# A change to a kernel

A Trainium2 kernel in raw Bass. Each change is traced through the code before it is run; then its result is given, and at the end why.

## The inputs

From the reference program:

~~~python
kernel_name = 'mk_recurrent_d2_jaxref_r8_963ed3'
~~~

The reference program's inputs, by name, type and shape:

~~~text
L0_attn_x: float32 [4, 1024, 128]
L0_attn_qkv_w: float32 [3072, 128]
L0_attn_out_w: float32 [128, 1024]
L0_attn_bias_p: float32 [16, 1, 1]
L0_attn_bias_a: float32 [16, 1, 1]
L0_attn_rope_freqs: float32 [32]
L0_ffn_attn_nw: float32 [128]
L0_ffn_attn_nb: float32 [128]
L0_ffn_wg: float32 [128, 8]
L0_ffn_inter_w: float32 [8, 128, 512]
L0_ffn_inter_b: float32 [8, 512]
L0_ffn_output_w: float32 [8, 512, 128]
L0_ffn_output_b: float32 [8, 128]
L0_ffn_res_inter_w: float32 [128, 512]
L0_ffn_res_inter_b: float32 [512]
L0_ffn_res_output_w: float32 [512, 128]
L0_ffn_res_output_b: float32 [128]
L0_ffn_res_coef: float32 [128, 2]
L1_attn_q_w: float32 [128, 128]
L1_attn_k_w: float32 [128, 128]
L1_attn_v_w: float32 [128, 128]
L1_attn_o_w: float32 [128, 128]
L1_attn_cs_w1: float32 [32, 128]
L1_attn_cs_b1: float32 [32]
L1_attn_cs_w2: float32 [16, 32]
L1_attn_cs_b2: float32 [16]
L1_attn_decay_params: float32 [16, 8]
L1_ffn_gate_W: float32 [8, 128]
L1_ffn_gate_b: float32 [8]
L1_ffn_wi_W: float32 [512, 128]
L1_ffn_wi_b: float32 [512]
L1_ffn_wo_W: float32 [128, 512]
L1_ffn_wo_b: float32 [128]
L1_ffn_lora_A: float32 [8, 4, 128]
L1_ffn_lora_B: float32 [8, 512, 4]
~~~

## The kernel

This version passes the check below. Parts that the changes do not touch are left out, as marked.

~~~python
from contextlib import ExitStack
import math
import concourse.bass as bass
from concourse import mybir
ALU = mybir.AluOpType
ACT = mybir.ActivationFunctionType
AX_X = mybir.AxisListType.X
F32 = mybir.dt.float32
BF16 = mybir.dt.bfloat16
I32 = mybir.dt.int32
U32 = mybir.dt.uint32
P = 128
B, S, D = 4, 1024, 128
NT = B * S // P
BT = S // P
H, DH = 16, 64
# ... lines 17 to 19 left out
CAP = B * S // E
SCALE = 1.0 / math.sqrt(DH)
ER = E * R
NZ = E + ER
NV = BT
RING = 4
DMA = 16
CH = 512
# ... lines 28 to 31 left out
TAB = 2 * S - P
FLEN = 2 * S
# ... lines 34 to 46 left out
def row_stats(v, ch, src, st, b, eps, sem_var):
# ... lines 48 to 53 left out
    n = slice(b * BT, b * BT + BT)
# ... lines 55 to 66 left out
def prepare(nc, K, io, sb, ps, sem):
# ... lines 68 to 91 left out
    hT = [sb(f"res_hidden_t{i}", [P, FT, CH]) for i in range(2)]
# ... lines 93 to 95 left out
    tp = [ps(f"prep_t{i}", [P, 2 * CH]) for i in range(2)]
    logit_bank, counts = ps("logit_ps", [P, CH]), ps("count_ps", [P, 2, NT, E])
    lps = logit_bank[:, 0:NT * (E + 2)].rearrange("p (t e) -> p t e", e=E + 2)
    pre, tot = counts[:, 0], counts[:, 1]
    op = [ps(f"res_out_ps{i}", [P, CH // P, D]) for i in range(2)]
    CT = CH // P
    NR = NT // CT
    X, XN, A, AT = K.XN, K.XN, K.SACC, sb("a_t", [P, B * S])
    vt = [sb(f"v_parts_a{i}", [P, H, 2, DH], BF16) for i in range(2)]
    v32 = [hT[0][:, c, :].rearrange("p (h d) -> p h d", d=DH) for c in range(2)]
# ... lines 106 to 108 left out
    vw = [(K.COS, K.SIN)[i // 2][:, i % 2, :].bitcast(BF16).rearrange("p (h a d) -> p h a d", a=2, d=DH) for i in range(4)]
    vb_ready, vb_hi, vb_lo, vb_wr = sem("vb_ready"), sem("vb_hi"), sem("vb_lo"), [sem(f"vb_wr{s}") for s in range(4)]
    vb_ps = [logit_bank[:].rearrange("p (h d) -> p h d", d=DH),
             counts[:].rearrange("p a t e -> p (a t e)").rearrange("p (h d) -> p h d", d=DH)]
    def v_tiles(n):
        return range(n - 1, n) if n >= 1 else range(0)
    def v_ps(c):
        return op[c][:].rearrange("p t d -> p (t d)").rearrange("p (h d) -> p h d", d=DH)
    def v_heads(c):
        return slice(c * H // 2, c * H // 2 + H // 2)
# ... lines 119 to 122 left out
    def hidden_ps(i):
        return tp[i // 2][:, i % 2 * CH:i % 2 * CH + CH]
# ... lines 125 to 130 left out
    with nc.Block() as block:
# ... lines 132 to 200 left out
        def _(v):
            ch = Chain(v, dve_own)
            def stats(b):
                n = slice(b * BT, b * BT + BT)
# ... lines 205 to 217 left out
            def affine(b):
                n = slice(b * BT, b * BT + BT)
# ... lines 220 to 279 left out
        def _(pe):
            def v_rows(t):
                pe.wait_ge(K.wv_in, DMA)
                pe.wait_ge(tr_out, turned_by("xn", t // BT))
                for c in range(2):
                    if t >= 1:
                        pe.wait_ge(va_taken, 2 * t + c - 1)
                    pe.matmul(op[c][:].rearrange("p t d -> p (t d)"), K.XNT[:, t * P:t * P + P],
                              K.wv[:, c * CH:c * CH + CH], start=True, stop=True).then_inc(va_ready, 1)
            pe.wait_ge(ident_ready, 1)
            def logits(b):
                pe.wait_ge(tr_out, turned_by("a", b))
                for t in range(b * BT, b * BT + BT):
                    mm = pe.matmul(lps[:, t, :], AT[:, t * P:t * P + P], wgc[:], start=True, stop=True)
                if b == B - 1:
                    mm.then_inc(logit_ready, 1)
            for n, (kind, b) in enumerate(turns):
# ... lines 297 to 300 left out
                for t in range(BT):
                    mm = pe.transpose(tp[n % 2][:, t * P:t * P + P], src[:, b * BT + t, :], K.ident[:])
                mm.then_inc(tr_ready, 1)
# ... lines 304 to 313 left out
            def hidden(j, i):
                if j >= 1:
                    pe.wait_ge(h_out, FT * (j - 1) + i + 1)
                pe.matmul(hidden_ps(i), w1r[:, i * P:i * P + P], AT[:, j * CH:j * CH + CH],
                          start=True, stop=True).then_inc(h_ready, 1)
            def out(j, i):
# ... lines 320 to 322 left out
                elif i == 0:
                    pe.wait_ge(va_taken, 2 * NV)
                pe.wait_ge(h_out, FT * j + i + 1)
                for c in range(CT):
                    mm = pe.matmul(op[s][:, c, :], hT[s][:, i, c * P:c * P + P], w2r[:, i, :],
                                   start=(i == 0 and c == 0), stop=(i == FT - 1), skip_group_check=True)
                if i == FT - 1:
                    mm.then_inc(o_ready, 1)
            def late(t):
                if t is None:
                    return
                for c in range(2):
                    if t >= 1:
                        pe.wait_ge(vb_lo, 2 * t + c - 1)
                    elif c == 0:
                        pe.wait_ge(idx_ready, 1)
                    pe.matmul(vb_ps[c].rearrange("p h d -> p (h d)"), K.XNT[:, (NV + t) * P:(NV + t + 1) * P],
                              K.wv[:, c * CH:c * CH + CH], start=True, stop=True).then_inc(vb_ready, 1)
# ... lines 341 to 364 left out
        def _(act):
# ... lines 366 to 383 left out
            for n, (kind, b) in enumerate(turns):
                dst = K.XNT if kind == "xn" else AT
                act.wait_ge(tr_ready, n + 1)
                rows = dst[:, b * S:b * S + S]
                act.copy(rows if kind == "a" else rows[:, ::-1], tp[n % 2][:]).then_inc(tr_out, 1)
# ... lines 389 to 419 left out
            for j in range(NR):
# ... lines 421 to 429 left out
                elif j < NR - 1:
# ... lines 431 to 448 left out
def experts(nc, K, io, sb, ps, sem):
# ... lines 450 to 453 left out
    pos, ang, tn = sb("pos", [P, S]), sb("ang", [P, S]), sb("turns", [P, S])
# ... lines 455 to 468 left out
    hp = [ps(f"hid_ps{i}", [P, CH]) for i in range(4)]
    op = [ps(f"out_ps{i}", [P, CAP // P, D]) for i in range(2)]
    tp = [ps(f"dt_ps{i}", [P, CH]) for i in range(2)]
# ... lines 472 to 474 left out
    with nc.Block() as block:
        @block.sync
        def _(sp):
# ... lines 478 to 480 left out
            for i in range(P // (DH // 2)):
# ... lines 482 to 497 left out
        def _(g):
            g.iota(pos[:], pattern=[[1, S]], base=0, channel_multiplier=0,
                   allow_small_or_imprecise_dtypes=True).then_inc(pos_made, 1)
            g.iota(dist[:], pattern=[[1, FLEN]], base=-(S - 1), channel_multiplier=0,
# ... lines 502 to 505 left out
            for h in range(2):
                g.wait_ge(pos_made, 5 + h)
                g.memset(sign[h * DH:h * DH + DH // 2, :], -1.0).then_inc(pos_made, 1)
        @block.tensor
        def _(pe):
            def turn(e):
# ... lines 512 to 514 left out
                for c in range(CT):
                    mm = pe.transpose(tp[e % 2][:, c * P:c * P + P], dx[e % RING][:, c, :], K.ident[:])
                mm.then_inc(dt_ready, 1)
# ... lines 518 to 525 left out
            def out(e):
# ... lines 527 to 529 left out
                for i in range(FT):
                    pe.wait_ge(h_out, FT * e + i + 1)
                    for c in range(CT):
                        mm = pe.matmul(op[s][:, c, :], hT[s][:, i, c * P:c * P + P], w2[e % RING][:, i, :],
                                       start=(i == 0 and c == 0), stop=(i == FT - 1), skip_group_check=True)
                mm.then_inc(o_ready, 1)
# ... lines 536 to 562 left out
        def _(v):
# ... lines 564 to 569 left out
            def residual(b):
                n = slice(b * BT, b * BT + BT)
# ... lines 572 to 601 left out
            for e in range(E):
# ... lines 603 to 607 left out
                elif e == B:
# ... lines 609 to 616 left out
def project(nc, K, io, sb, ps, sem):
    qk_ready, pair, turned = sem("qk_ready"), sem("pair"), sem("rope_turned")
# ... lines 619 to 622 left out
    t1 = [sb(f"rope_cos{i}", [P, 2, CH]) for i in range(2)]
    rq = [sb(f"rotated{i}", [P, 2, CH]) for i in range(4)]
    parts = [sb(f"qk_parts{i}", [P, 4, CH], BF16) for i in range(4)]
    pp = [ps(f"proj_ps{i}", [P, 4, CH]) for i in range(2)]
    NC = S // CH
    XNT = K.XNT
# ... lines 629 to 642 left out
    def rope(v, gi, j):
        c, s, r = j % NC, j % 2, j % 4
        cs = slice(c * CH, c * CH + CH)
        q4 = pp[s][:].rearrange("p (k w) c -> p k w c", w=2)
        v.wait_ge(qk_ready, gi * NJ + (j + 1))
        v.tensor_tensor(q4[:, :, 1, :], q4[:, :, 1, :], SIN[:, :, cs], ALU.mult).then_inc(turned, 1)
        v.tensor_tensor(t1[s][:], q4[:, :, 0, :], COS[:, :, cs], ALU.mult).then_inc(turned, 1)
        v.wait_ge(lo_ready, gi * NJ + max(j, 1))
        v.wait_ge(turned, gi * (2 * NJ) + 2 * (j + 1))
        v.tensor_tensor(rq[r][:], q4[:, :, 1, :], t1[s][:], ALU.add).then_inc(pair, 1)
    def hi_part(act, gi, j):
        s = j % 4
        act.wait_ge(pair, gi * NJ + (j + 3))
# ... lines 656 to 661 left out
    def write(act, gi, j):
        b, c, s = j // NC, j % NC, j % 4
        act.wait_ge(lo_ready, gi * NJ + (j + 2 + LEAD))
        act.dma_start(K.qkscr[bass.ds(gi + b * G, 1), :, :, c * CH:c * CH + CH].rearrange("o p k c -> (o p) k c"),
                      parts[s][:]).then_inc(qk_wr[s], DMA)
    with nc.Block() as block:
        @block.sync
        def _(sp):
            with sp.Fori(0, G // 2 - 1) as gh:
                for r in range(2):
                    sp.wait_ge(qk_ready, gh * (2 * NJ) + (r + 1) * NJ)
                    sp.dma_start(wqk[r][:], io["wqk"][bass.ds(gh * 2 + (r + 2), 1)].rearrange("o p k m -> (o p) k m")).then_inc(wqk_in[r], DMA)
            for s in range(4):
                sp.wait_ge(qk_wr[s], DMA * NJ // 4 + 1)
            for s in range(2):
                load_scores_in(sp, K, 0, s)
                for k in range(4):
                    load_table(sp, K, 0, s, k)
        @block.gpsimd
        def _(g):
            def gather(t):
                g.indirect_dma_start(out=K.MOE[:, t, :], out_offset=None, in_=K.eout,
                                     in_offset=bass.IndirectOffsetOnAxis(K.gather_idx[:, t:t + 1], 0),
                                     bounds_check=E * CAP - 1, oob_is_err=False).then_inc(gath, DMA)
            def mix(b):
                n = slice(b * BT, b * BT + BT)
                g.tensor_tensor(K.MOE[:, n, :], K.MOE[:, n, :], last_axis(K.coef_moe[:, n], D), ALU.mult).then_inc(mixed, 1)
            def mix_in(b):
                n = slice(b * BT, b * BT + BT)
                g.wait_ge(mixed, b + 1)
                g.tensor_tensor(K.G0[:, n, :], K.G0[:, n, :], K.MOE[:, n, :], ALU.add).then_inc(mix_ready, 1)
            for gi in range(G):
                for j, b, c in jobs():
                    lo_part(g, gi, j)
                    n = gi * NJ + j
                    if n == 0:
                        for s in range(2):
                            g.wait_ge(K.e_wr[s], DMA * E // 2)
                    if n < 3 * NT // 2:
                        if n % 3 < 2:
                            gather(n // 3 * 2 + n % 3)
                    elif n % 2 == 0:
                        k = (n - 3 * NT // 2) // 2
                        if k == 0:
                            g.wait_ge(gath, DMA * NT)
                        (mix, mix_in)[k % 2](k // 2)
        @block.vector
        def _(v):
            for _ in range(2):
                v.nop().then_inc(pair, 1)
            v.nop().then_inc(lo_ready, LEAD + 1)
            with v.Fori(0, G) as gi:
                for j, b, c in jobs():
                    rope(v, gi, j)
        @block.scalar
        def _(act):
            for s in range(4):
                act.nop().then_inc(qk_wr[s], 1)
            def step(gi, u, there):
                if there(u + LEAD):
                    hi_part(act, gi, u + LEAD)
                if there(u):
                    write(act, gi, u)
            run_jobs(act, step)
            act.wait_ge(mix_ready, B)
            act.activation(K.G0[:], K.G0[:], ACT.Silu).then_inc(g0_ready, 1)
            for s in range(4):
                act.wait_ge(qk_wr[s], G * (DMA * NJ // 4) + 1)
        @block.tensor
        def _(pe):
            with pe.Fori(0, G // 2) as gh:
                for r in range(2):
                    pe.wait_ge(wqk_in[r], gh * DMA + DMA)
                    for j, b, c in jobs():
                        s = j % 2
                        pe.wait_ge(pair, gh * (2 * NJ) + (r * NJ + j + 1))
                        x, lo = XNT[:, b * S:b * S + S], c * CH
                        for i in range(4):
                            rows = x[:, S - lo - CH:S - lo][:, ::-1] if i < 2 else x[:, lo:lo + CH]
                            mm = pe.matmul(pp[s][:, i, :], wqk[r][:, i, :], rows, start=True, stop=True)
                        mm.then_inc(qk_ready, 1)
def load_scores_in(sp, K, ix, s):
    q = K.qkscr[bass.ds(ix % B * G + ix // B, 1)].rearrange("o p k c -> (o p) k c")
    rows = slice(s * DH, s * DH + DH)
    sp.dma_start(K.QS[s][0:DH, :], q[rows, 0, :]).then_inc(K.qk_in[s], DMA)
# ... lines 747 to 754 stand in the diff
    sp.dma_start(K.TB[s][:, k * n:k * n + n], tab).then_inc(K.tab_in[s], DMA)
def attend(nc, K, io, sb, ps, sem):
    qk_in, tab_in = K.qk_in, K.tab_in
    v_in, wo_in = [sem(f"av_in{s}") for s in range(2)], sem("aw_in")
    s_ready, biased, exped = sem("s_ready"), sem("biased"), sem("exped")
    turned, hi_act, hi_dve = sem("turned"), sem("hi_by_act"), sem("hi_by_dve")
    low_made, lo_in = sem("low_made"), [sem(f"lo_in{i}") for i in range(4)]
# ... lines 762 to 768 stand in the diff
    NP, NL = 4, 4
    PR = [sb(f"probs{i}", [P, S]) for i in range(NP)]
    LQ = [sb(f"probs_lo{i}", [P, S], BF16) for i in range(NL)]
    ident16 = sb("ident_bf16", [P, P], BF16)
    PT = sb("probs_t_hi", [P, 2 * BT, BT, P], BF16)
    LO = sb("probs_t_lo", [P, 2 * BT, BT, P], BF16)
    WB = sb("wo_parts", [P, 2, H, P], BF16)
    OH = [sb(f"out_t_hi{i}", [P, CH], BF16) for i in range(2)]
    OL = [sb(f"out_t_lo{i}", [P, CH], BF16) for i in range(2)]
    SH = sb("share", [P, 4, D])
    ot_hi, wo_ready = [sem(f"ot_hi{c}") for c in range(2)], sem("wo_ready")
    neg_max, row_sum = sb("neg_max", [P, 16]), sb("row_sum", [P, 16])
    inv = sb("inv_sum", [P, 16])
    gate = sb("wait_holder", [P, 2])
    sp_ = [ps(f"score_ps{i}", [P, S]) for i in range(2)]
    tp = [ps(f"turn_ps{i}", [P, BT, P], BF16) for i in range(2)]
    ov = [ps(f"pv_ps{i}", [P, 4, P]) for i in range(2)]
    PRB = [PR[i][:].bitcast(BF16)[:, 1::2] for i in range(NP)]
    def by_dve(n):
        return n % 2 == 1
    def copied(eng, it, n):
        if by_dve(n):
            eng.wait_ge(hi_dve, at(it, BT, (n + 1) // 2))
        else:
            eng.wait_ge(hi_act, at(it, BT, n // 2 + 1))
# ... lines 794 to 800 stand in the diff
            step(0, u, lambda x: 0 <= x < U)
        with eng.Fori(0, NI - 1) as it:
            for u in range(U):
                step(it, u, lambda x: True)
        for u in range(U):
            step(NI - 1, u, lambda x: x < U)
# ... lines 807 to 813 stand in the diff
                row = H * 2 * DH
                v = bass.AP(tensor=K.vscr.tensor, offset=(ix % B) * (BT * P * row) + ((ix // B) * 2 + s) * (2 * DH),
                            ap=[[row, P], [P * row, BT], [1, 2 * DH]])
                sp.dma_start(VV[s][:], v).then_inc(v_in[s], DMA)
            def lo_turn(it, n):
                r = n % U
                sp.wait_ge(low_made, at(it, U, n + 1))
                if n % BT == 0 and not (isinstance(it, int) and it == 0):
                    sp.wait_ge(pv_ready, at(it, 2, n // BT - 1))
                sp.sem_inc(add_begun, 1)
                sp.dma_start(LO[:, r, :, :], LQ[n % NL][:], transpose=True).then_inc(lo_in[n % NL], DMA)
            def units(g, b, last=False):
                it = g * B + b
                for n in range(U):
                    lo_turn(it, n)
                    s = n // BT
                    if n % BT == 2 and not (isinstance(it, int) and it == 0):
                        sp.wait_ge(op_ready, at(it, 4, 2 * (s + 1) - 4))
                        load_v(it, s)
                    if n in LOADS and not (last and b == B - 1):
                        s = LOADS.index(n)
                        sp.wait_ge(s_ready, at(it, U, BT * (s + 1)))
                        sp.wait_ge(biased, at(it, U, BT * (s + 1)))
# ... lines 837 to 844 stand in the diff
            sp.dma_start(WO[:], io["wo2"].rearrange("h p m -> p h m")).then_inc(wo_in, DMA)
            for b in range(B):
                units(0, b)
            with sp.Fori(1, G - 1) as g:
                for b in range(B):
                    units(g, b)
            for b in range(B):
# ... lines 852 to 869 stand in the diff
                    copied(pe, it, n - 2)
                for k in range(BT):
                    mm = pe.transpose(tp[n % 2][:, k, :], PRB[n % NP][:, k * P:k * P + P], ident16[:])
                mm.then_inc(turned, 1)
            def by_v(it, hh, j):
                h = hh % 2
                if j == 0:
                    pe.wait_ge(v_in[h], at(it, DMA, DMA * (hh // 2 + 1)))
                    copied(pe, it, BT * hh + BT - 2)
                    copied(pe, it, BT * hh + BT - 1)
                if j == HI_STEPS:
                    for i in range(NL):
                        pe.wait_ge(lo_in[i], at(it, DMA * U // NL, DMA * BT // NL * (hh + 1)))
                i = j // 2
                if j == 0 or j == 2:
                    pe.wait_ge(scaled, at(it, 4, 2 * hh + i + 1))
                for k in range(j % 2 * 4, j % 2 * 4 + 4):
                    if j < HI_STEPS:
                        r = BT * h + 4 * i
                        mm = pe.matmul(ov[i][:], VV[h][:, k, :], PT[:, r:r + 4, k, :], start=(k == 0),
                                       stop=False, skip_group_check=True)
                    else:
                        for c in range(2):
                            r = BT * h + 4 * c
                            mm = pe.matmul(ov[c][c * DH:c * DH + DH], VV[h][:, k, 0:DH], LO[:, r:r + 4, k, :],
                                           start=False, stop=(k == BT - 1), skip_group_check=True)
                if j == V_STEPS - 1:
                    mm.then_inc(pv_ready, 1)
            def out(it, hh):
                w = it // B * 2 + hh % 2
                pe.wait_ge(wo_ready, 2)
                w_hi, w_lo = [WB[:, i, bass.ds(w, 1), :].rearrange("p o m -> p (o m)") for i in range(2)]
                for c in range(2):
                    pe.wait_ge(ot_ready[c], at(it, 2, hh + 1))
                    for k in range(4):
                        q = slice(k * P, k * P + P)
                        pe.matmul(ov[c][:, k, :], OH[c][:, q], w_hi, start=(k == 0), stop=False, skip_group_check=True)
                        pe.matmul(ov[c][:, k, :], OH[c][:, q], w_lo, start=False, stop=False, skip_group_check=True)
                        mm = pe.matmul(ov[c][:, k, :], OL[c][:, q], w_hi, start=False, stop=True, skip_group_check=True)
# ... lines 909 to 918 stand in the diff
                    by_v(it, n // BT, n % BT)
            pe.wait_ge(zeroed, 2)
            run(pe, step)
        @block.vector
        def _(v):
            def bias_max(it, n):
                s, t = n // BT % 2, n % BT
                v.wait_ge(s_ready, at(it, U, n + 1))
                if t == 0:
                    v.wait_ge(tab_in[s], (it + n // U) // B * (4 * DMA) + 4 * DMA)
                if not (isinstance(it, int) and it == 0 and n < 2):
                    v.wait_ge(exped, at(it, U, n - 1))
                j = t * P
                v.memset(gate[:, n % 2:n % 2 + 1], 0.0)
                v.tensor_tensor_reduce(SB[n % 2][:], sp_[n % 2][:], TB[s][:, j:j + S], -1.0, 3.0e38,
                                       ALU.add, ALU.min, neg_max[:, n % 16:n % 16 + 1]).then_inc(biased, 1)
            def invert(it, hh):
                h = hh % 2
                v.wait_ge(exped, at(it, U, BT * (hh + 1)))
                v.wait_ge(scaled, at(it, 4, 2 * hh + 2))
                v.reciprocal(inv[:, BT * h:BT * h + BT], row_sum[:, BT * h:BT * h + BT]).then_inc(recip, 1)
            def split_wo():
                v.wait_ge(wo_in, DMA)
                v.tensor_copy(WB[:, 0, :, :], WO[:]).then_inc(wo_ready, 1)
                v.wait_ge(wo_ready, 1)
                v.tensor_tensor(WB[:, 1, :, :], WO[:], WB[:, 0, :, :], ALU.subtract).then_inc(wo_ready, 1)
            def untile(it, n):
                if n % BT == 1 and not (isinstance(it, int) and it == 0 and n < U):
                    v.wait_ge(pv_ready, at(it, 2, n // BT - 1))
                v.wait_ge(turned, at(it, U, n + 1))
                v.tensor_copy(PT[:, n % U, :, :], tp[n % 2][:]).then_inc(hi_dve, 1)
            def take_out(it, hh):
                v.wait_ge(pv_ready, at(it, 2, hh + 1))
                v.tensor_copy(OH[1][:], ov[1][:].rearrange("p t q -> p (t q)")).then_inc(ot_hi[1], 1)
                for c in range(2):
                    v.wait_ge(ot_hi[c], at(it, 2, hh + 1))
                    v.tensor_tensor(OL[c][:], ov[c][:].rearrange("p t q -> p (t q)"), OH[c][:],
                                    ALU.subtract).then_inc(ot_ready[c], 1)
            def scale_share(it, hh):
                h = hh % 2
                v.wait_ge(recip, at(it, 2, hh + 1))
                v.wait_ge(op_ready, at(it, 4, 2 * hh + 1))
                v.wait_ge(added, at(it, 2, hh + 1))
                v.tensor_tensor(SH[:], ov[0][:], last_axis(inv[:, BT * h:BT * h + 4], D), ALU.mult).then_inc(scaled, 1)
                v.wait_ge(op_ready, at(it, 4, 2 * hh + 2))
                v.wait_ge(scaled, at(it, 4, 2 * hh + 2))
                for k in range(4):
                    row = (it % B) * BT + 4 + k
                    acc = K.SACC[:, row, :] if isinstance(row, int) else K.SACC[:, bass.ds(row, 1), :].rearrange("p o d -> p (o d)")
                    ins = v.scalar_tensor_tensor(out=acc, in0=ov[1][:, k, :], scalar=inv[:, BT * h + 4 + k:BT * h + 5 + k],
                                                 in1=acc, op0=ALU.mult, op1=ALU.add)
                ins.then_inc(scaled, 1)
            def step(it, u, there):
                n = u + LV
                hh, j = n // BT, n % BT
                if isinstance(it, int) and it == 0 and u == 4 - LS:
                    split_wo()
                if there(n) and j == OUT_STEP:
# ... lines 977 to 983 stand in the diff
                if there(u + LT) and by_dve(u + LT):
                    untile(it, u + LT)
            v.memset(K.SACC[:], 0.0).then_inc(zeroed, 1)
            v.tensor_copy(ident16[:], K.ident[:]).then_inc(zeroed, 1)
            v.nop().then_inc(scaled, 2)
            run(v, step)
        @block.scalar
        def _(act):
            def exp(it, n):
                act.wait_ge(biased, at(it, U, n + 1))
                if not (isinstance(it, int) and it == 0 and n < NP):
                    act.wait_ge(turned, at(it, U, n - NP + 1))
                    act.wait_ge(low_made, at(it, U, n - NP + 1))
                m = n % 16
                if n % BT == 0 and not (isinstance(it, int) and it == 0 and n < U):
                    act.wait_ge(recip, at(it, 2, n // BT - 1))
                act.activation(PR[n % NP][:], SB[n % 2][:], ACT.Exp, bias=neg_max[:, m:m + 1], scale=-1.0,
                               accum_out=row_sum[:, m:m + 1]).then_inc(exped, 1)
            def untile(it, n):
                if n % BT == 0 and not (isinstance(it, int) and it == 0 and n < U):
                    act.wait_ge(pv_ready, at(it, 2, n // BT - 1))
                act.wait_ge(turned, at(it, U, n + 1))
                act.copy(PT[:, n % U, :, :], tp[n % 2][:]).then_inc(hi_act, 1)
            def take_out(it, hh):
                act.wait_ge(pv_ready, at(it, 2, hh + 1))
                act.copy(OH[0][:], ov[0][:].rearrange("p t q -> p (t q)")).then_inc(ot_hi[0], 1)
            def step(it, u, there):
                n = u + LV
                if there(n) and n % BT == OUT_STEP:
                    take_out(it, n // BT)
                if there(u + LE):
                    exp(it, u + LE)
                if there(u + LT) and not by_dve(u + LT):
                    untile(it, u + LT)
            run(act, step)
        @block.gpsimd
        def _(g):
            def low(it, n):
                g.wait_ge(exped, at(it, U, n + 1))
                if not (isinstance(it, int) and it == 0 and n < NL):
                    g.wait_ge(lo_in[n % NL], at(it, DMA * U // NL, DMA * (n // NL)))
                g.tensor_tensor(LQ[n % NL][:], PR[n % NP][:], PRB[n % NP], ALU.subtract).then_inc(low_made, 1)
            def add_share(it, h):
                g.wait_ge(scaled, at(it, 4, 2 * h + 3))
                g.sem_inc(add_begun, 1)
                row = (it % B) * BT
                acc = K.SACC[:, row:row + 4, :] if isinstance(row, int) else K.SACC[:, bass.ds(row, 4), :]
                g.tensor_tensor(acc, acc, SH[:], ALU.add).then_inc(added, 1)
            def step(it, u, there):
                if there(u + LT):
                    low(it, u + LT)
                if there(u) and u % BT == BT - 2:
                    add_share(it, u // BT)
            g.wait_ge(zeroed, 1)
            g.nop().then_inc(added, 1)
            run(g, step)
def recur(nc, K, io, sb, ps, sem):
    x_in = [sem("x_again_in"), sem("x_rest_in")]
    vo_in = sem("vo_in")
    w_in, base_ready = sem("rw_in"), sem("base_ready")
    var_ready, rstd_ready, half_ready = sem("var1_ready"), sem("rstd1_ready"), sem("half1_ready")
    xn_ready, made, kv_ready = sem("xn1_ready"), sem("made"), sem("kv_ready")
    scanned, weighed, weighed_used, s1_ready, s1_out = (sem("scanned"), sem("weighed"), sem("weighed_used"),
                                                        sem("s1_ready"), sem("s1_out"))
    own, pool_own, joined = sem("recur_dve"), sem("recur_pool"), sem("joined")
    aux_made, aux_out, lam_raw = sem("aux_made"), sem("aux_out"), sem("lam_raw")
    st = NormStats(sb, "ln1")
    neg_half = sb("neg_half1", [P, NT])
    prod = [sb(f"s0_g0_{i}", [P, BT, D]) for i in range(2)]
    lbf = sb("lora_b_f32", [3 * ER, F])
    wz, gb = sb("gate_lora_a", [P, NZ]), sb("gate_b", [P, E])
    ZL = sb("z_rows", [P, NT, NZ])
    io8, r1, hot, col = sb("iota8_1", [P, NT, E]), sb("route1_1", [P, NT, E]), sb("onehot1", [P, NT, E]), sb("cols1", [P, 2, NT])
    wz_in, iota_ready = sem("wz_in"), sem("iota1_ready")
    max_sub, exp_ready = sem("max1_sub"), sem("exp1_ready")
    wq, wk = sb("q_w", [P, P]), sb("k_w", [P, P])
# ... lines 1060 to 1063 left out
    QT, KT = sb("q_t", [P, 2, S]), sb("k_t", [P, 2, S])
    C1, LAM = sb("cs_hidden", [D // 4, S]), sb("lam", [P, 2, S])
    SC, WT = sb("state", [P, 2, S]), sb("q_state", [P, 2, S])
    pj = [ps(f"made_ps{i}", [P, S]) for i in range(2)]
    so = ps("s1_ps", [P, BT, P])
    ax = [ps(f"aux_ps{i}", [P, CH]) for i in range(2)]
# ... lines 1070 to 1076 left out
    AT = [(0, 2), (2, 4), (4, 5), (5, 6), (6, 7), (7, 8), (8, 10), (10, 11)]
# ... lines 1078 to 1082 left out
    with nc.Block() as block:
# ... lines 1084 to 1106 left out
        def _(v):
# ... lines 1108 to 1153 left out
            first = slice(0, BT)
# ... lines 1155 to 1173 left out
        def _(g):
# ... lines 1175 to 1178 left out
            def rstd(b):
                n = slice(b * BT, b * BT + BT)
                g.wait_ge(var_ready, b + 1)
                g.tensor_tensor(st.rstd[:, n], st.var[:, n], neg_half[:, n], ALU.pow).then_inc(rstd_ready, 1)
            def join(b):
                n = slice(b * BT, b * BT + BT)
# ... lines 1185 to 1208 left out
        def _(act):
# ... lines 1210 to 1214 left out
            def take_aux(b, i):
                kind, c = JOBS[i]
                src, half = ax[(NA * b + i) % 2], slice(c * CH, c * CH + CH)
                act.wait_ge(aux_made, NA * b + i + 1)
                if kind == "turn":
                    ins = act.copy(XNT[:, b * S + c * CH:b * S + c * CH + CH], src[:])
                elif kind == "c1":
                    ins = act.activation(C1[:, half], src[0:D // 4, :], ACT.Tanh, bias=c1b[:, 0:1])
                elif kind == "k":
# ... lines 1224 to 1226 left out
                elif kind == "c2":
# ... lines 1228 to 1233 left out
                elif kind == "q":
# ... lines 1235 to 1256 left out
        def _(pe):
            def made_rows(n):
# ... lines 1259 to 1261 left out
                for c in range(2):
                    half = slice(c * CH, c * CH + CH)
                    mm = pe.matmul(pj[n % 2][:, half], wv[:, f, :], XNT[:, b * S + c * CH:b * S + c * CH + CH],
                                   start=True, stop=True)
                mm.then_inc(made, 1)
            def aux(b, i):
# ... lines 1268 to 1272 left out
                x = XNT[:, b * S + c * CH:b * S + c * CH + CH]
                if kind == "turn":
                    if c == 0:
                        pe.wait_ge(xn_ready, b + 1)
                    for k in range(4):
                        mm = pe.transpose(dst[:, k * P:k * P + P], XN[:, b * BT + 4 * c + k, :], K.ident[:])
                elif kind == "c1":
                    pe.wait_ge(aux_out, job_end(b, "turn", c))
                    mm = pe.matmul(dst[0:D // 4, :], c1w[:], x, start=True, stop=True)
                elif kind == "c2":
                    pe.wait_ge(aux_out, job_end(b, "c1", c))
                    mm = pe.matmul(dst[:], c2w[:], C1[:, c * CH:c * CH + CH], start=True, stop=True)
                elif kind == "z":
                    for t in range(BT):
                        mm = pe.matmul(dst[:, t * NZ:t * NZ + NZ], XNT[:, (b * BT + t) * P:(b * BT + t + 1) * P], wz[:],
                                       start=True, stop=True)
                else:
                    mm = pe.matmul(dst[:], (wk if kind == "k" else wq)[:], x, start=True, stop=True)
                mm.then_inc(aux_made, 1)
            def share(n):
# ... lines 1293 to 1296 left out
                for t in range(BT):
                    mm = pe.matmul(so[:, t, :], WT[:, n % 2, t * P:t * P + P], wo[:, f, :],
                                   start=(f == 0 and t % 4 == 0), stop=(f == FE - 1), skip_group_check=True)
                mm.then_inc(weighed_used, 1)
# ... lines 1301 to 1317 left out
def finish(nc, K, io, sb, ps, sem):
# ... lines 1319 to 1322 left out
    ZT = sb("z_t_parts", [3 * ER, B * S], BF16)
    z_up = sem("z_up")
    hT = [sb(f"fhid{i}", [P, FT, CH]) for i in range(2)]
    Y = [sb(f"y{i}", [P, 4, D]) for i in range(2)]
    pb = [ps(f"fin_ps{i}", [P, CH]) for i in range(8)]
    NJ = NT // 4
    with nc.Block() as block:
# ... lines 1330 to 1338 left out
        def _(g):
            for j in range(NJ):
                g.wait_ge(mixed, j + 1)
                n = slice(4 * j, 4 * j + 4)
                g.tensor_tensor(K.X[:, n, :], K.X[:, n, :], K.S1[:, n, :], ALU.add).then_inc(x2_ready, 1)
        @block.tensor
        def _(pe):
            for j in range(NJ):
                for t in range(4):
                    mm = pe.transpose(pb[j][0:3 * ER, t * P:t * P + P], ZM[:, 4 * j + t, :], K.ident[:])
                mm.then_inc(zt_ready, 1)
            pe.wait_ge(zt_out, NJ)
            def hidden(j):
                for i in range(FT):
                    if j >= 1:
                        pe.wait_ge(h_out, FT * (j - 1) + i + 1)
                    pe.matmul(pb[i][:], wi[:, i * P:i * P + P], K.XNT[:, j * CH:j * CH + CH], start=True, stop=False)
                    pe.matmul(pb[i][:], lb[:, i * P:i * P + P], ZT[:, j * CH:j * CH + CH],
                              start=False, stop=True).then_inc(h_ready, 1)
            def out(j):
                s = j % 2
                o = pb[4 + s]
                if j >= 2:
                    pe.wait_ge(y_ready, j - 1)
                for i in range(FT):
                    pe.wait_ge(h_out, FT * j + i + 1)
                    for c in range(4):
                        mm = pe.matmul(o[:, c * P:c * P + P], hT[s][:, i, c * P:c * P + P], wo[:, i, :],
                                       start=(i == 0 and c == 0), stop=(i == FT - 1), skip_group_check=True)
                mm.then_inc(o_ready, 1)
            hidden(0)
            for j in range(NJ):
                if j + 1 < NJ:
                    hidden(j + 1)
                out(j)
        @block.scalar
        def _(act):
            for j in range(NJ):
                act.wait_ge(zt_ready, j + 1)
                act.copy(ZT[:, j * CH:j * CH + CH], pb[j][0:3 * ER, :]).then_inc(z_up, 1)
            def relu(j):
                for i in range(FT):
                    act.wait_ge(h_ready, FT * j + i + 1)
                    if j >= 2 and i == 0:
                        act.wait_ge(o_ready, j - 1)
                    act.activation(hT[j % 2][:, i, :], pb[i][:], ACT.Relu, bias=wib[:, i:i + 1]).then_inc(h_out, 1)
            def gate(j):
                act.wait_ge(y_ready, j + 1)
                act.activation(Y[j % 2][:], Y[j % 2][:], ACT.Silu).then_inc(g1_ready, 1)
            for j in range(NJ):
                relu(j)
                if j >= 1:
                    gate(j - 1)
            gate(NJ - 1)
        @block.vector
        def _(v):
            low = slice(2 * ER, 3 * ER)
            for j in range(NJ):
                v.wait_ge(z_up, j + 1)
                v.tensor_tensor(ZT[low, j * CH:j * CH + CH], pb[j][low, :], ZT[low, j * CH:j * CH + CH],
                                ALU.subtract).then_inc(zt_out, 1)
            for j in range(NJ):
                s, n = j % 2, slice(4 * j, 4 * j + 4)
                v.wait_ge(o_ready, j + 1)
                if j >= 2:
                    v.wait_ge(mixed, j - 1)
                v.tensor_tensor(Y[s][:], pb[4 + s][:].rearrange("p (t d) -> p t d", d=D), mid_axis(wob[:], 4),
                                ALU.add).then_inc(y_ready, 1)
                v.wait_ge(g1_ready, j + 1)
                v.tensor_tensor(K.S1[:, n, :], K.S1[:, n, :], Y[s][:], ALU.mult).then_inc(mixed, 1)
def program(nc, io):
    with ExitStack() as outer:
        def maker(stack):
            def sb(name, shape, dt=F32):
                return stack.enter_context(nc.sbuf_tensor(name, shape, dt))
            def ps(name, shape, dt=F32):
                return stack.enter_context(nc.psum_tensor(name, shape, dt))
            return sb, ps
        def sem(name):
            return outer.enter_context(nc.semaphore(name))
        sb, _ = maker(outer)
        K = Shared()
        K.ident = sb("ident", [P, P])
        K.G0, K.SACC = sb("g0", [P, NT, D]), sb("s0", [P, NT, D])
        K.disp = nc.dram_tensor("dispatch", [E * CAP, D], F32, kind="Internal").ap()
        K.eout = nc.dram_tensor("expert_rows", [E * CAP, D], F32, kind="Internal").ap()
        K.fscr = nc.dram_tensor("bias_by_distance", [H, FLEN], F32, kind="Internal").ap()
        K.vscr = nc.dram_tensor("v_parts", [NT, P, H, 2 * DH], BF16, kind="Internal").ap()
        K.qkscr = nc.dram_tensor("qk_parts", [B * G, P, 4, S], BF16, kind="Internal").ap()
        def run(block):
            with ExitStack() as own:
                block_sb, block_ps = maker(own)
                block(nc, K, io, block_sb, block_ps, sem)
        K.qk_in, K.tab_in = [[sem(f"{n}_in{s}") for s in range(2)] for n in ("aqk", "at")]
# ... lines 1433 to 1438 stand in the diff
            with ExitStack() as layer0:
                sb0, _ = maker(layer0)
                K.XNT = sb0("xn_t", [P, B * S])
                K.wv, K.wv_in = sb0("wv", [P, H * DH]), sem("wv_in")
                K.eo, K.e_wr = [sb0(f"expert_out{i}", [P, CAP // P, D]) for i in range(2)], [sem("e_wr0"), sem("e_wr1")]
                K.wqk, K.wqk_in = [sb0(f"wqk{i}", [P, 4, P]) for i in range(2)], [sem(f"wqk_in{i}") for i in range(2)]
                K.COS, K.SIN = sb0("cos_tables", [P, 2, S]), sb0("sin_tables", [P, 2, S])
                K.coef_moe, K.gather_idx = sb0("coef_moe", [P, NT]), sb0("gather_idx", [P, NT], U32)
                with ExitStack() as moe:
                    sb_moe, _ = maker(moe)
                    K.XN, K.coef_res = sb_moe("xn", [P, NT, D]), sb_moe("coef_res", [P, NT])
                    K.w1 = [sb_moe(f"w1_{i}", [P, F]) for i in range(RING)]
                    K.w2 = [sb_moe(f"w2_{i}", [P, FT, D]) for i in range(RING)]
                    K.dx = [sb_moe(f"dispatched{i}", [P, CAP // P, D]) for i in range(RING)]
                    K.w_in, K.d_in = [sem(f"w_in{s}") for s in range(RING)], [sem(f"d_in{s}") for s in range(RING)]
                    run(prepare)
                    run(experts)
                K.MOE = sb0("moe_rows", [P, NT, D])
                run(project)
            run(attend)
        K.X = sb("x1", [P, NT, D])
        K.XN, K.XNT, K.S1 = sb("xn1", [P, NT, D]), sb("xn1_t", [P, B * S]), sb("s1", [P, NT, D])
        K.lb, K.wi, K.wo1 = sb("lora_b_parts", [3 * ER, F], BF16), sb("wi", [P, F]), sb("wo_t", [P, FT, D])
        K.wib, K.wob = sb("wi_b", [P, FT]), sb("wo_b", [P, D])
        K.ZM, K.fin_in = sb("z_masked", [P, NT, 3 * ER]), sem("fin_in")
        run(recur)
        run(finish)
def layouts(inp):
    import numpy as np
    a = {k: np.ascontiguousarray(v) for k, v in inp.items()}
    c = np.ascontiguousarray
    qkv = a["L0_attn_qkv_w"].reshape(3, H, DH, D)
    def pair(w):
        return w.reshape(G, P, D).transpose(0, 2, 1)
    def swapped(w):
        return np.concatenate([w[:, DH // 2:], w[:, :DH // 2]], axis=1)
    wqk = np.stack([pair(qkv[0]), pair(swapped(qkv[0])), pair(qkv[1]), pair(swapped(qkv[1]))], axis=2)
    wo = a["L0_attn_out_w"].reshape(D, H, DH).transpose(1, 2, 0)
    wo2 = np.concatenate([wo, wo], axis=1)
    he = a["L1_attn_v_w"].reshape(H, 8, D)
    vrep = np.repeat(he.transpose(2, 1, 0)[:, :, :, None], 8, axis=3).reshape(D, 8, P)
    ow = a["L1_attn_o_w"].reshape(D, H, 8)
    orep = np.repeat(ow.transpose(1, 2, 0)[:, None], 8, axis=1).reshape(P, 8, D)
    cs2 = np.repeat(a["L1_attn_cs_w2"].T[:, :, None], 8, axis=2).reshape(D // 4, P)
    return dict(
        x=a["L0_attn_x"], wqk=c(wqk), wv=c(a["L0_attn_qkv_w"][2 * H * DH:].T), wo2=c(wo2),
        bias_p=a["L0_attn_bias_p"].reshape(H, 1), bias_a=a["L0_attn_bias_a"].reshape(H, 1), freqs=a["L0_attn_rope_freqs"],
        attn_nw=a["L0_ffn_attn_nw"], attn_nb=a["L0_ffn_attn_nb"], wg=a["L0_ffn_wg"], inter_w=a["L0_ffn_inter_w"],
        inter_b=c(a["L0_ffn_inter_b"].reshape(E, FT, P).transpose(2, 0, 1)), output_w=a["L0_ffn_output_w"], output_b=a["L0_ffn_output_b"],
        res_inter_w=a["L0_ffn_res_inter_w"], res_inter_b=c(a["L0_ffn_res_inter_b"].reshape(FT, P).T),
        res_output_w=a["L0_ffn_res_output_w"], res_output_b=a["L0_ffn_res_output_b"], res_coef=a["L0_ffn_res_coef"],
        q_w=c(a["L1_attn_q_w"].T), k_w=c(a["L1_attn_k_w"].T), v_w=c(vrep), o_w=c(orep), cs_w1=c(a["L1_attn_cs_w1"].T),
        cs_b1=a["L1_attn_cs_b1"].reshape(D // 4, 1), cs_w2=c(cs2),
        cs_b2=c(np.repeat(a["L1_attn_cs_b2"], 8).reshape(P, 1)), decay=a["L1_attn_decay_params"].reshape(P, 1),
        wz=c(np.concatenate([a["L1_ffn_gate_W"].T, a["L1_ffn_lora_A"].reshape(E * R, D).T], axis=1)),
        gate_b=a["L1_ffn_gate_b"], wi=c(a["L1_ffn_wi_W"].T), wi_b=c(a["L1_ffn_wi_b"].reshape(FT, P).T), wo_t=c(a["L1_ffn_wo_W"].T),
        wo_b=a["L1_ffn_wo_b"], lora_b=c(a["L1_ffn_lora_B"].transpose(0, 2, 1).reshape(E * R, F)),
    )
def kernel(**inputs):
    import numpy as np
    import concourse.bacc as bacc
    from concourse.bass_utils import run_bass_kernel_spmd
    nc = bacc.Bacc("TRN2", target_bir_lowering=False, num_devices=1)
    arrays, aps = {}, {}
    for name, a in layouts(inputs).items():
        arrays[f"in_{name}"] = a
        aps[name] = nc.dram_tensor(f"in_{name}", a.shape, mybir.dt.from_np(a.dtype), kind="ExternalInput").ap()
    aps["out"] = nc.dram_tensor("out_0", [B, S, D], F32, kind="ExternalOutput").ap()
    program(nc, aps)
    r = run_bass_kernel_spmd(nc, [arrays], core_ids=[0])
    return r.results[0]["out_0"]
~~~

## The check

Each version is built for the chip and then run in the instruction-level simulator with its race detector on. The run must end, and the outputs must be finite and agree with the reference within bounds. A version can fail by a data race, a semaphore race, a deadlock, NaN or inf, wrong values, a read of memory that it has not written, or a refusal by the build. The simulator fills memory that was never written with NaN and refuses most reads of bytes that still belong to an earlier tile. The race detector takes semaphore waits and drains, with what follows from them, as order. Queue order serves between TensorE's matmuls and transposes, except in the row-tile case below; on another engine it does not order a compute instruction's write after an earlier compute instruction's read, whatever the distance. It also counts as data races, when nothing orders them, two engines on one PSUM bank and 32-partition quadrant, reads included; two matmuls from different row tiles of one tiling mode into one bank and quadrant; and two Pool instructions in which different Q7 cores both read or both write the same 16 partitions, the cores being counted from each operand's start partition. A wait on an engine's compute instruction covers its earlier compute instructions. Most reads of SBUF or PSUM bytes last written under another tensor's name are refused, padding included.

## Change 1, to the kernel above

~~~diff
--- before.py
+++ after.py
@@ -747,8 +747,10 @@
     sp.dma_start(K.QS[s][DH:P, :], q[rows, 1, :]).then_inc(K.qk_in[s], DMA)
     sp.dma_start(K.KS[s][0:DH, :], q[rows, 2, :]).then_inc(K.qk_in[s], DMA)
     sp.dma_start(K.KS[s][DH:P, :], q[rows, 2, :]).then_inc(K.qk_in[s], DMA)
-    sp.dma_start(K.KL[s][0:DH, :], q[rows, 3, :]).then_inc(K.qk_in[s], DMA)
-    sp.dma_start(K.KL[s][DH:P, :], q[rows, 3, :]).then_inc(K.qk_in[s], DMA)
+    sp.dma_start(K.QX[s][DH:P, :], q[rows, 0, :]).then_inc(K.qk_in[s], DMA)
+    for c in range(2):
+        cols = slice(c * CH, c * CH + CH)
+        sp.dma_start(K.KL[s][c * DH:c * DH + DH, cols], q[rows, 3, cols]).then_inc(K.qk_in[s], DMA)
 def load_table(sp, K, g, s, k):
     n = TAB // 4
     tab = bass.AP(tensor=K.fscr.tensor, offset=(g * 2 + s) * FLEN + k * n, ap=[[1, P], [1, n]])
@@ -762,7 +764,7 @@
     pv_ready, ot_ready, op_ready, zeroed = sem("pv_ready"), [sem(f"ot_ready{c}") for c in range(2)], sem("op_ready"), sem("acc_zeroed")
     scaled, added, add_begun = sem("scaled"), sem("added"), sem("add_begun")
     recip = sem("recip")
-    QS, KS, KL, TB = K.QS, K.KS, K.KL, K.TB
+    QS, QX, KS, KL, TB = K.QS, K.QX, K.KS, K.KL, K.TB
     VV = [sb(f"v_hi_lo{s}", [P, BT, 2 * DH], BF16) for s in range(2)]
     WO = sb("wo_rows", [P, H, P])
     SB = [sb(f"scores{i}", [P, S]) for i in range(2)]
@@ -794,7 +796,7 @@
     NI = B * G
     U = 2 * BT
     LV = 2
-    LS, LE, LT = LV + 11, LV + 10, LV + 9
+    LS, LE, LT = LV + 12, LV + 11, LV + 9
     HI_STEPS, V_STEPS, OUT_STEP, PROJ_STEP = 4, 6, 6, 7
     def run(eng, step):
         for u in range(-LS, 0):
@@ -807,7 +809,7 @@
     def at(it, n, add):
         return it * n + add
     with nc.Block() as block:
-        LOADS = (BT, U - 1)
+        LOADS = (BT - 2, U - 2)
         @block.sync
         def _(sp):
             def load_v(ix, s):
@@ -837,8 +839,10 @@
                         load_scores_in(sp, K, it + 1, s)
                     if LOADS[0] < n <= LOADS[0] + 4 and b == B - 1 and not last:
                         load_table(sp, K, g + 1, 0, n - LOADS[0] - 1)
-                    k = n + U - LOADS[1] - 1
-                    if k < 4 and b == 0 and not (isinstance(it, int) and it == 0):
+                    k = (n - LOADS[1] - 1) % U
+                    if k < 4 and n > LOADS[1] and b == B - 1 and not last:
+                        load_table(sp, K, g + 1, 1, k)
+                    elif k < 4 and n < BT and b == 0 and not (isinstance(it, int) and it == 0):
                         load_table(sp, K, g, 1, k)
             for s in range(2):
                 load_v(0, s)
@@ -852,18 +856,24 @@
                 units(G - 1, b, last=True)
         @block.tensor
         def _(pe):
+            halves = [slice(c * CH, c * CH + CH) for c in range(2)]
             def scores(it, n):
-                s, t, k = n // BT % 2, n % BT, n // U
-                if t == 0:
-                    pe.wait_ge(qk_in[s], at(it, 6 * DMA, 6 * DMA * (k + 1)))
+                s, k = n // BT % 2, n // U
+                if n % BT == 0:
+                    pe.wait_ge(qk_in[s], at(it, 7 * DMA, 7 * DMA * (k + 1)))
                 if not (isinstance(it, int) and it == 0 and n < 2):
                     pe.wait_ge(biased, at(it, U, n - 1))
-                o, q = sp_[n % 2], slice(t * P, t * P + P)
-                cs = [slice(c * CH, c * CH + CH) for c in range(2)]
-                for c in range(2):
-                    pe.matmul(o[:, cs[c]], QS[s][:, q], KS[s][:, cs[c]], start=True, stop=False)
-                    mm = pe.matmul(o[:, cs[c]], QS[s][:, q], KL[s][:, cs[c]], start=False, stop=True)
-                mm.then_inc(s_ready, 1)
+                q = slice(n % BT * P, n % BT * P + P)
+                for cs in halves:
+                    pe.matmul(sp_[n % 2][:, cs], QS[s][:, q], KS[s][:, cs], start=True, stop=False)
+            def low_keys(n):
+                s = n // BT % 2
+                for i in range(2):
+                    q = slice((n + i) % BT * P, (n + i) % BT * P + P)
+                    for c, cs in enumerate(halves):
+                        rows = slice(c * DH, c * DH + DH)
+                        mm = pe.matmul(sp_[i][:, cs], (QS, QX)[c][s][rows, q], KL[s][rows, cs], start=False, stop=True)
+                    mm.then_inc(s_ready, 1)
             def turn(it, n):
                 pe.wait_ge(exped, at(it, U, n + 1))
                 if not (isinstance(it, int) and it == 0 and n < 2):
@@ -909,10 +919,14 @@
                     mm.then_inc(op_ready, 1)
             def step(it, u, there):
                 n = u + LV
-                if there(u + LS):
+                pair = there(u + LS) and (u + LS) % 2 == 0
+                if pair:
                     scores(it, u + LS)
                 if there(u + LT):
                     turn(it, u + LT)
+                if pair:
+                    scores(it, u + LS + 1)
+                    low_keys(u + LS)
                 if there(n) and n % BT == PROJ_STEP:
                     out(it, n // BT)
                 if there(n) and n % BT < V_STEPS:
@@ -977,7 +991,7 @@
                     take_out(it, hh)
                 if there(u + LS):
                     bias_max(it, u + LS)
-                if there(n) and j == V_STEPS - 1:
+                if there(n) and j == HI_STEPS:
                     invert(it, hh)
                 if there(n) and j == PROJ_STEP:
                     scale_share(it, hh)
@@ -1433,6 +1447,7 @@
         with ExitStack() as heads:
             sb_in, _ = maker(heads)
             K.QS = [sb_in(f"q_hi_lo{s}", [P, S], BF16) for s in range(2)]
+            K.QX = [sb_in(f"q_hi_again{s}", [P, S], BF16) for s in range(2)]
             K.KS = [sb_in(f"k_hi_hi{s}", [P, S], BF16) for s in range(2)]
             K.KL = [sb_in(f"k_lo_lo{s}", [P, S], BF16) for s in range(2)]
             K.TB = [sb_in(f"bias_tab{s}", [P, TAB]) for s in range(2)]
~~~

### Trace

1. Hunks in order.
 - `load_scores_in`: `KL` is now loaded by halves, rows 0:64 with columns 0:512 and rows 64:128 with columns 512:1024. `QX` rows 64:128 take part 0 of q. Semaphore `qk_in`.
 - `attend` names `QX`.
 - `LS, LE` go from 13, 12 to 14, 13; `LT` stays 11.
 - `LOADS` goes from (8, 15) to (6, 14).
 - Table loads for head 1 may spill into the previous `units` call.
 - PE: `scores` keeps only the `KS` product, `low_keys` adds `KL` for a pair, and `step` works in pairs (banks of `sp_`, `s_ready`).
 - DVE: `invert` moves from j=5 to j=4.
 - `program` allocates `K.QX`, two [128,1024] bf16.

2. Is the count of 7 right? DMAs per load: QS 2, KS 2, QX 1, KL 2, so 7*16 = 112. The wait is `at(it, 7 * DMA, 7 * DMA * (k + 1))`: 112 at it=0, k=0, and 224 for n=16 in it=0. Each s has its own semaphore, and a reload is issued only after the previous full count has been consumed by PE. The counts match. `project` calls `load_scores_in` too, and `K.QX` sits in the `heads` stack opened before it, so the name exists.

3. Is anything read unwritten? c=0 reads `QS[0:64]` and `KL[0:64, 0:512]`; c=1 reads `QX[64:128]` and `KL[64:128, 512:1024]`. Every one of these is written by the DMAs above. `QX` rows 0:64 and the other quarters of `KL` are never read.

4. Values: QS holds q hi and q lo, and KS holds k hi twice, so the first product is (hi+lo)*k_hi. The low part adds q_hi*k_lo in each half. The dropped term is q_lo*k_lo, of order 2^-16 or less relative to the score. This stays inside any sensible bound.

5. Matmul legality and PSUM. Operands start at partitions 0 or 64 on both sides, K=64, N=512 fp32, one bank each. `sp_` takes 4 banks, `tp` 2, `ov` 2: 8 in all, unchanged. `scores` with start=True clears only its own bank; between it and `low_keys` come transposes into `tp` and scores into the other `sp_`, so the bits of sp_[0] survive until accumulation.

6. Do different row tiles meet in one bank? Low matmuls: row tile 0 writes banks (sp_[0], half 0) and (sp_[1], half 0); row tile 64 writes half 1 of each. No bank receives both 64-row tiles. The preceding and following writers of those banks are 128-row matmuls, another tiling mode, and the Trainium skill's tensor engine page says matmuls start and complete in program order. The same rule makes the `then_inc` on the c=1 matmul cover the c=0 one.

7. `s_ready`: `mm.then_inc` stands inside the i loop, so two per pair, 16 per it. Prologue u=-14 gives pair 0,1; a middle trip u=0 gives 14,15; u=14 gives 28,29; the last `it` at u=0 gives 14,15 and then none. n is even, so n%2 is i and both units share s.

8. Deadlock through pairing? PE step u (even): scores(u+14) needs bias_max(u+12), DVE step u-2; turn(u+11) needs exp(u+11), ACT step u-2; scores(u+15) needs bias_max(u+13), DVE step u-1, whose s_ready came at PE step u-2 and whose exped is exp(u+11). DVE step u then waits for this step's `low_keys`. Every edge points backward.

9. Edges with the tail. `take_out` at DVE step 4 waits for pv_ready from PE step 3, and PE step 6 needs bias_max(18) of DVE step 4. `scale_share` at DVE step 5 needs `out` at PE step 5, before scores(20). `out` needs take_out on DVE and ACT step 4; ACT step 3 needs only biased(16), DVE step 2. No loop arises.

10. `invert` and `exp`: exp(16), ACT step 3, waits recip for head 0, made in DVE step 2 (j=4 is v=2). Had it stayed at j=5, DVE step 3 would still precede; either way DVE reaches it. `invert` reads row_sum 0:8 after exped 8, and exp(16) rewrites slot 0 only after recip. inv's old half was last used by scale_share, whose completion `scaled` covers. For exp(24), ACT step 11, invert is at DVE step 10. Closed.

11. PR ring: exp(n) at ACT step n-13 waits turn(n-4) and low(n-4), at steps n-15. Backward. SB ring: bias_max(n) waits exp(n-2). neg_max slot n%16 was freed long before.

12. Early reload of QS/QX/KS/KL: at n=6 sync waits s_ready and biased >= 16*it+8, so units 0 to 7, their low products included, have finished. At n=14 it waits 16*it+16. Is there a cycle? scores(16) at PE step 2 needs lo_turn(6), from low(6) at Pool step -5; by_v's lo_in wait at PE step 2 needs lo_turn(7), and at step 10 lo_turn(15), behind a wait for biased 16, DVE step 1. Fine.

13. Tables. TB[0]: n=7..10 of b=3 give k=0..3, after the biased wait at n=6. TB[1]: `k = (n - 15) % 16`; n=15 of b=3 gives k=0 for g+1, then b=0 of the next group gives n=0,1,2 for k=1,2,3; n=15 of b=0 has k=0 but fails n<8. Four per group, none doubled; it=0 skips and `last` issues no g+1 loads. bias_max(24), DVE step 10, needs sync unit 18: low(18) at Pool step 7, load_v's op_ready from PE step 5, pv_ready from step 3. All earlier. bias_max(16), DVE step 2, needs sync n=10: low(10) at step -1 and op_ready of the previous it. Closed.

14. Space: +4 KiB. `attend`: 32.5 (ident, G0, SACC) + 16 + 15 (heads) + VV 4, WO 8, SB 8, PR 16, LQ 8, PT 32, LO 32, WB 8, OH/OL 4, SH 2, small 0.5: about 186 KiB of some 208 usable (the SBUF page). `prepare` and `experts` have omitted tensors, so their totals cannot be formed; printed parts come to roughly 190 KiB or less.

15. Weighing: no fault found. The riskiest new access is the accumulation by 64-row tiles into `sp_`, closed by `rows = slice(c * DH, c * DH + DH)` tied to bank half c. What remains is space in `prepare` and `experts` and the treatment of row tiles. The forecast is a pass.

Verdict before the run: it passes the check (chance of passing: 80 in 100).

### Result

The version passed the check. It also gave the right result on a Trainium2 chip.

## Why change 1 passed

A near version deadlocked:

~~~text
DeadlockException: Deadlock detected!
simulate(): machine quiescent with 9 timeline(s) still parked — deadlock:
  Core 0: DVE waits for SP, SP waits for PL, PL waits for ACT, ACT waits for DVE.
  The program has branches, so an instruction said to be still to come may never run.
  Core 0: DVE is stuck at I-5175 (EventSemaphore, just before kernel.py:944): at_in1 (Sem103) is 112 and must be >= 128. SP I-3062 (DMACopy, kernel.py:757) adds 16 on each pass of its loop, and SP is stuck in that loop at I-3161; 5 more instructions would add to it.
[cut]
~~~

From that version to this one:

~~~diff
--- before.py
+++ after.py
@@ -840,6 +840,8 @@
                     if LOADS[0] < n <= LOADS[0] + 4 and b == B - 1 and not last:
                         load_table(sp, K, g + 1, 0, n - LOADS[0] - 1)
-                    k = n + U - LOADS[1] - 1
-                    if k < 4 and b == 0 and not (isinstance(it, int) and it == 0):
+                    k = (n - LOADS[1] - 1) % U
+                    if k < 4 and n > LOADS[1] and b == B - 1 and not last:
+                        load_table(sp, K, g + 1, 1, k)
+                    elif k < 4 and n < BT and b == 0 and not (isinstance(it, int) and it == 0):
                         load_table(sp, K, g, 1, k)
             for s in range(2):
~~~

The easiest place to break is the quarter-table schedule for head 1. `LOADS` now ends at 14 instead of 15. The old `k = n + U - LOADS[1] - 1` would give n + 1, so at b = 0 only k = 1, 2, 3 are issued (n = 0, 1, 2) and k = 0 never.

The near version has exactly that line. Its message reads `at_in1` 112 where 128 is needed: four first loads give 64, and the next group's three give 48. DVE's wait in `bias_max`, `v.wait_ge(tab_in[s], (it + n // U) // B * (4 * DMA) + 4 * DMA)`, asks for 128 when it + n // U reaches 4. ACT then lacks `biased`, Pool lacks `exped` and SP lacks `low_made`; these semaphores are likely, as the message names only the engines.

In this version `k = (n - LOADS[1] - 1) % U` gives 0 at n = 15, and `if k < 4 and n > LOADS[1] and b == B - 1 and not last:` issues it for g + 1. The `elif` issues 1, 2, 3 in the next group. That is 64 per group. The early load is safe for the old table, because SP at n = 14 has already waited for `biased` at 16 * it + 16. The rule, a wait needs as many increments as it counts, comes from the code and the message.

The trace in hindsight. The forecast was right. Step 13 decided it: k = 0 at n = 15 of b = 3, then k = 1, 2, 3 at n = 0, 1, 2, four per group. The near run confirms that this count matters.

Step 7 says "n is even, so n%2 is i"; n % 2 is 0, and (n + i) % 2 is i. Step 9 says "ACT step 3 needs only biased(16)"; `exp` of unit 16 also waits for `recip` (as step 10 says), `turned` and `low_made`, and `untile` of unit 14 for `turned`. These come from earlier steps (`recip` from DVE step 2), except `turned` for unit 14, which comes from PE step 3, the same step; that turn needs only `exp` of unit 14 at ACT step 1 and earlier copies, so no loop arises.

Step 14's "roughly 190 KiB or less" for `prepare` and `experts` was a guess over left-out lines; the result settles that both fit, and the doubt on row tiles.

To carry over. When a load point inside a unit loop moves, list which pieces each trip issues across the wrap into the next call, and compare their sum with the constant in the consumer's wait. Check too that a piece moved earlier still follows the last read of the buffer it overwrites.
